# A change to a kernel

A Trainium2 kernel in raw Bass. Each change is traced through the code before it is run; then its result is given, and at the end why.

## The inputs

From the reference program:

~~~python
kernel_name = 'mk_decoder_preln_d1_seqx_r4_682b52'
~~~

The reference program's inputs, by name, type and shape:

~~~text
x: float32 [8, 512, 256]
ctx_1024: float32 [8, 64, 256]
mask_BxSxS2_if1: int32 [8, 512, 64]
L0_attn_w_qkv: float32 [768, 256]
L0_attn_w_out: float32 [256, 256]
L0_xattn_Wq: float32 [256, 256]
L0_xattn_bq: float32 [256]
L0_xattn_Wk: float32 [256, 256]
L0_xattn_bk: float32 [256]
L0_xattn_Wv: float32 [256, 256]
L0_xattn_bv: float32 [256]
L0_xattn_Wo: float32 [256, 256]
L0_xattn_bo: float32 [256]
L0_ffn_Wqkv: float32 [768, 256]
L0_ffn_bqkv: float32 [768]
L0_ffn_Wo: float32 [256, 256]
L0_ffn_bo: float32 [256]
L0_ffn_g1: float32 [256]
L0_ffn_be1: float32 [256]
L0_ffn_g2: float32 [256]
L0_ffn_be2: float32 [256]
L0_ffn_Wg: float32 [8, 256]
L0_ffn_W1: float32 [8, 256, 1024]
L0_ffn_b1: float32 [8, 1024]
L0_ffn_W2: float32 [8, 1024, 256]
L0_ffn_b2: float32 [8, 256]
~~~

## The kernel

This version passes the check below. Parts that the changes do not touch are left out, as marked.

~~~python
from contextlib import ExitStack
import concourse.bass as bass
from concourse import mybir
F32 = mybir.dt.float32
BF16 = mybir.dt.bfloat16
I32 = mybir.dt.int32
U32 = mybir.dt.uint32
ALU = mybir.AluOpType
ACT = mybir.ActivationFunctionType
AX = mybir.AxisListType
P = 128
B, S, D = 8, 512, 256
KD = D // P
TILES = S // P
HEADS, HD = 16, 16
WINDOW, PREFIX = 128, 16
CTX = 64
PAIRS = HEADS // 2
PARTS = 6
SPLIT_ROWS = PARTS * HD
SHIFT_ROWS = SPLIT_ROWS + 2
Q_PARTS = (0, 0, 0, 1, 1, 2)
K_PARTS = (0, 1, 2, 0, 1, 0)
EPS = 1e-5
QK_SCALE = HD ** -0.5
GROUP = 4
GROUPS = HEADS // GROUP
HEAD_COLS = 3 * 256 + 128
GROUP_COLS = GROUP * HEAD_COLS + 256
NEG = -(2.0 ** 30)
NEG_MASK = -(2.0 ** 100)
class Signal:
    def __init__(self, ctx, nc, name, per, ahead=0):
        self.sem = ctx.enter_context(nc.semaphore(name))
        self.per, self.ahead = per, ahead
    def count(self, n, k):
        return n * self.per + (k + self.ahead)
def group_heads(g):
    return range(GROUP * g, GROUP * g + GROUP)
def wait_apart(eng, passed, sem, value):
    eng.wait_ge(sem, value)
    eng.sem_inc(passed.sem, 1)
def layernorm_statistics(nc, dve, x, stats, moments, passed, sig_stats, sig_moments, n):
    for c in range(TILES):
        nc.vector.bn_stats(stats[:, c, :], x[:, c, :]).then_inc(sig_stats.sem, 1)
    wait_apart(dve, passed, sig_stats.sem, sig_stats.count(n, TILES))
    for c in range(TILES):
        nc.vector.bn_aggr(moments[:, c, :], stats[:, c, :]).then_inc(sig_moments.sem, 1)
def layernorm_rstd(nc, pool, moments, veps, eps, half, rstd, sig_moments, sig_veps, sig_rstd, n):
    pool.wait_ge(sig_moments.sem, sig_moments.count(n, TILES))
    nc.gpsimd.tensor_tensor(veps[:, :], moments[:, :, 1], eps, ALU.add).then_inc(sig_veps.sem, 1)
    pool.wait_ge(sig_veps.sem, sig_veps.count(n, 1))
    nc.gpsimd.tensor_tensor(rstd[:, :], veps[:, :], half, ALU.pow).then_inc(sig_rstd.sem, 1)
def layernorm_apply(nc, dve, x, out, moments, rstd, sig_rstd, sig_done, n):
    dve.wait_ge(sig_rstd.sem, sig_rstd.count(n, 1))
    for c in range(TILES):
        nc.vector.tensor_scalar(out[:, c, :], x[:, c, :], moments[:, c, 0:1], rstd[:, c:c + 1],
                                ALU.subtract, ALU.mult).then_inc(sig_done.sem, 1)
CROSS_FILLS = ["s3", "oT0", "oT1", "out0", "out1", "xT2_0", "xT2_1", "q2_0", "q2_1", "shiftT2", "out2_0", "out2_1"]
FILLS = ["xT0", "xT1", "q0", "q1", "s3", "k0", "k1", "oT0", "oT1", "out0", "out1", "v0", "v1", "vg", "xT2_0", "xT2_1",
         "q2_0", "q2_1", "shiftT2", "ctxT", "shiftT", "k2", "v2", "s0", "out2_0", "out2_1", "s1", "s2"]
WINDOW_FILLS = [f for f in FILLS if f not in CROSS_FILLS]
# ... lines 63 to 70 stand in the diff
        def sb(name, shape, dt=F32):
            return ctx.enter_context(nc.sbuf_tensor(name, shape, dt))
        def signal(name, per, ahead=0):
            return Signal(ctx, nc, name, per, ahead)
        def cross_signal(name, per, ahead=0):
            return Signal(ctx, nc, name, per, ahead - per)
        identf = sb("identf", [P, P])
        ident = sb("ident", [P, P], BF16)
        mask_qk = sb("mask_qk", [P, 2, 256], BF16)
        mask_kq = sb("mask_kq", [P, 640], BF16)
        mask_prefix = sb("mask_prefix", [P, 256], BF16)
        prefix_rows = sb("prefix_rows", [P, HEADS])
        ctx_rows = sb("ctx_rows", [P, D])
        w_qkv = sb("w_qkv", [P, KD, 3 * D])
        w_out = sb("w_out", [P, KD, D])
        w_q2 = sb("w_q2", [P, KD, D])
        w_k2 = sb("w_k2", [P, KD, D])
        w_v2 = sb("w_v2", [P, KD, D])
        w_o2 = sb("w_o2", [P, KD, D])
        b_q2 = sb("b_q2", [P, KD])
        b_q2s = sb("b_q2s", [P, KD])
        b_k2 = sb("b_k2", [P, KD])
        b_v2 = sb("b_v2", [P, D])
        b_o2 = sb("b_o2", [P, D])
        half = sb("half", [P, TILES])
        eps = sb("eps", [P, TILES])
        x_in = sb("x_in", [P, TILES, D])
        x_res = sb("x_res", [P, TILES, D])
        stats = sb("stats", [P, TILES, 6])
        moments = sb("moments", [P, TILES, 2])
        veps = sb("veps", [P, TILES])
        rstd = sb("rstd", [P, TILES])
        stats2 = sb("stats2", [P, TILES, 6])
        moments2 = sb("moments2", [P, TILES, 2])
        veps2 = sb("veps2", [P, TILES])
        rstd2 = sb("rstd2", [P, TILES])
        xn = sb("xn", [P, TILES, D])
        xT = sb("xT", [P, KD, S])
        xT2 = xT
        parts = sb("parts", [P, 3, 4, S], BF16)
        rest = sb("rest", [P, 4, S])
        q_rows = sb("q_rows", [SHIFT_ROWS, HEADS, S], BF16)
        k_rows = sb("k_rows", [SHIFT_ROWS, HEADS, S], BF16)
        v_ones = sb("v_ones", [P, TILES, HEADS, 32])
        v_prefix = sb("v_prefix", [P, HEADS, 32])
        top = sb("top", [P, TILES, HEADS])
        top_prefix = sb("top_prefix", [P, 2, HEADS])
        top2 = sb("top2", [P, TILES, HEADS])
        shift = sb("shift", [P, TILES, P], BF16)
        shiftT = sb("shiftT", [P, S], BF16)
        shift2, shiftT2 = shift, shiftT
        probs = sb("probs", [P, 2, GROUP_COLS])
        rden = sb("rden", [P, S])
        sums = sb("sums", [P, 2, S])
        rsum = sb("rsum", [P, 2, TILES, GROUP, 1])
        heads_out = sb("heads_out", [P, TILES, D])
        xn2 = heads_out
        oT = sb("oT", [P, KD, S])
        oT2 = sb("oT2", [P, KD, S])
        x1 = sb("x1", [P, TILES, D])
        ctx_in = sb("ctx_in", [2 * CTX, D])
        mask_in = sb("mask_in", [P, TILES, CTX], I32)
        mask_add = sb("mask_add", [P, TILES, 2, CTX], BF16)
        ctxT = sb("ctxT", [P, KD, 2, CTX])
        k2_parts = sb("k2_parts", [P, 3, KD, CTX], BF16)
        k2_rest = sb("k2_rest", [P, KD, CTX])
        k2_rows = sb("k2_rows", [SHIFT_ROWS, HEADS, CTX], BF16)
        v2 = sb("v2", [P, D])
        v2pair = sb("v2pair", [P, D])
        q2_parts = sb("q2_parts", [P, 3, KD, S], BF16)
        q2_rest = sb("q2_rest", [P, KD, S])
# ... lines 142 to 176 left out
        max_full = signal("max_full", CROSS_MAX + WINDOW_MAX, -CROSS_MAX)
        max_free = signal("max_free", CROSS_MAX + WINDOW_MAX, 2 - CROSS_MAX)
        top_joined = signal("top_joined", 1)
        shift_hi = signal("shift_hi", 1)
        shift_ready = signal("shift_ready", 1)
# ... lines 182 to 219 left out
        def released(n, name):
            by_name = {"vg": (vprefix_ready, 1), "shiftT": (shiftT_ready, 1), "shiftT2": (shiftT2_ready, 1),
# ... lines 222 to 230 left out
        def window_max(n, f):
            if isinstance(n, int) and n == 0:
                return CROSS_MAX + f
            return f if f < MAX_BEFORE else f + CROSS_MAX
        def cross_max(n, f):
            return f if isinstance(n, int) and n == B else MAX_BEFORE + f
# ... lines 237 to 254 left out
        with nc.Block() as block:
            @block.sync
            def _(sp):
# ... lines 258 to 320 left out
                def iteration(n, last):
# ... lines 322 to 342 left out
                    for part in range(2):
                        sp.dma_start(q_rows[SPLIT_ROWS + part:SPLIT_ROWS + part + 1, :, :],
                                     shiftT[part * HEADS:(part + 1) * HEADS, :]).then_inc(shift_stacked.sem, 16)
# ... lines 346 to 363 left out
            def _(pool):
# ... lines 365 to 368 left out
                nc.gpsimd.memset(shift[:, :, :], 0.0).then_inc(consts_set.sem, 1)
# ... lines 370 to 380 left out
                def iteration(n, window=True, cross=True, last=False):
                    if window:
                        low_parts(n, range(4))
                    if cross:
# ... lines 385 to 393 left out
                    if window:
# ... lines 395 to 404 left out
                iteration(0, cross=False)
# ... lines 406 to 408 left out
                iteration(B, window=False)
            @block.vector
            def _(dve):
# ... lines 412 to 430 left out
                def window_maxima(n, fills):
                    for f in fills:
                        maximum(n, window_max(n, f), window_fill, f)
# ... lines 434 to 452 left out
                def shift_parts(n, tops, out, hi, ready):
                    nc.vector.tensor_scalar(out[:, :, 0:HEADS], tops[:, :, :], -1.0, None,
                                            ALU.mult).then_inc(hi.sem, 1)
                    dve.wait_ge(hi.sem, hi.count(n, 1))
                    nc.vector.scalar_tensor_tensor(out[:, :, HEADS:2 * HEADS], tops[:, :, :], -1.0,
                                                   out[:, :, 0:HEADS], ALU.mult, ALU.subtract
                                                   ).then_inc(ready.sem, 1)
                def normalise_heads(n, g):
                    ps = work_take(dve, n, f"s{g}").rearrange("p (c j w) -> p c j w", c=TILES, w=32)
                    k = g + 1 if g < GROUPS - 1 else 0
                    nc.vector.reciprocal(rsum[:, g % 2, :, :, :], ps[:, :, :, HD:HD + 1]).then_inc(sums_recip.sem, 1)
                    dve.wait_ge(sums_recip.sem, sums_recip.count(n, k))
                    cols = slice(GROUP * HD * g, GROUP * HD * (g + 1))
                    nc.vector.tensor_tensor(heads_out[:, :, cols].rearrange("p c (j w) -> p c j w", w=HD), ps[:, :, :, 0:HD],
                                            rsum[:, g % 2, :, :, :].broadcast_to([P, TILES, GROUP, HD]),
                                            ALU.mult).then_inc(heads_ready.sem, 1)
                def normalise_cross(n, tile):
                    dve.wait_ge(probs_used.sem, probs_used.count(n, tile + 1))
                    nc.vector.reciprocal(rden[:, :], ps_out[:, 1, :]).then_inc(out2_recip.sem, 1)
                    dve.wait_ge(out2_recip.sem, out2_recip.count(n, tile + 1))
                    nc.vector.tensor_tensor(oT2[:, tile, :], ps_out[:, 0, :], rden[:, :],
                                            ALU.mult).then_inc(oT2_ready.sem, 1)
                def residual(n, names, base, out, sig):
                    for i, name in enumerate(names):
                        ps = work_take(dve, n, name)
                        nc.vector.tensor_tensor(out[:, 2 * i:2 * i + 2, :], ps.rearrange("p (c d) -> p c d", c=2),
                                                base[:, 2 * i:2 * i + 2, :], ALU.add).then_inc(sig.sem, 1)
                def context_query_rest(n):
                    for tile in range(KD):
                        ps = work_take(dve, n, f"q2_{tile}")
                        dve.wait_ge(q2_hi.sem, q2_hi.count(n, tile + 1))
                        nc.vector.scalar_tensor_tensor(q2_rest[:, tile, :], ps, b_q2s[:, tile:tile + 1], q2_parts[:, 0, tile, :],
                                                       ALU.add, ALU.subtract).then_inc(q2_left.sem, 1)
                def context_key_rest(n):
                    ps = work_take(dve, n, "k2")
                    dve.wait_ge(k2_hi.sem, k2_hi.count(n, KD))
                    for tile in range(KD):
                        nc.vector.scalar_tensor_tensor(k2_rest[:, tile, :], ps[:, tile * CTX:(tile + 1) * CTX],
                                                       b_k2[:, tile:tile + 1], k2_parts[:, 0, tile, :],
                                                       ALU.add, ALU.subtract).then_inc(k2_left.sem, 1)
                def context_values(n):
                    ps = work_take(dve, n, "v2")
                    nc.vector.tensor_tensor(v2[:, :], ps[:, 0:D], b_v2[:, :], ALU.add).then_inc(v2_biased.sem, 1)
                    dve.wait_ge(v2_biased.sem, v2_biased.count(n, 1))
                    nc.vector.tensor_tensor(v2pair[:, :], v2[:, :], ctx_rows[:, :], ALU.mult).then_inc(v2_ready.sem, 1)
                def iteration(n, window=True, cross=True, last=False):
                    if window:
                        split_rest(n, (0, 1))
                    if cross:
                        normalise_heads(n, GROUPS - 1)
                    if window:
                        split_rest(n, (2, 3))
                    if cross:
                        dve.wait_ge(xres_loaded.sem, xres_loaded.count(n, 0))
                        dve.wait_ge(x2_stored.sem, x2_stored.count(n, 0))
                        residual(n, ("out0", "out1"), x_res, x1, x1_ready)
                        dve.wait_ge(x1_ready.sem, x1_ready.count(n, 2))
                        layernorm_statistics(nc, dve, x1, stats2, moments2, passed, ln2_stats, ln2_moments, n)
                        layernorm_apply(nc, dve, x1, xn2, moments2, rstd2, ln2_rstd, ln2_done, n)
                    if window:
                        if isinstance(n, int) and n == 0:
                            dve.wait_ge(consts_loaded.sem, 16 * N_CONST)
                        prefix_values(n)
                    if cross:
                        dve.wait_ge(mask_loaded.sem, mask_loaded.count(n, 0))
                        nc.vector.tensor_scalar(mask_add[:, :, :, :],
                                                mask_in[:, :, :].unsqueeze(2).broadcast_to([P, TILES, 2, CTX]), 0, NEG_MASK,
                                                ALU.is_equal, ALU.mult).then_inc(mask_ready.sem, 1)
                        context_query_rest(n)
                    if window:
                        window_maxima(n, range(MAX_BEFORE))
# ... lines 524 to 530 stand in the diff
                        dve.wait_ge(top_joined.sem, top_joined.count(n, 1))
# ... lines 532 to 539 stand in the diff
                        normalise_heads(n, 0)
                    if cross:
                        residual(n, ("out2_0", "out2_1"), x1, x1, x2_ready)
                    if window:
                        normalise_heads(n, 1)
                        if not last:
                            ln_first(n + 1)
                        normalise_heads(n, 2)
                dve.wait_ge(consts_set.sem, 7)
                dve.sem_inc(max_free.sem, 2)
                dve.sem_inc(x2_stored.sem, 16)
                ln_first(0)
                iteration(0, cross=False)
                with dve.Fori(1, B - 1) as n:
                    iteration(n)
                iteration(B - 1, last=True)
                iteration(B, window=False)
            @block.scalar
            def _(act):
                def copy_out(n, name, sig, pieces):
                    ps = work_take(act, n, name)
                    for out, src in pieces(ps):
                        nc.scalar.activation(out, src, ACT.Copy).then_inc(sig.sem, 1)
                def high_parts(n, tiles):
                    for j in tiles:
                        ps = work_take(act, n, ("q0", "q1", "k0", "k1")[j])
                        nc.scalar.activation(parts[:, 0, j, :], ps, ACT.Copy,
                                             scale=QK_SCALE if j < 2 else 1.0).then_inc(part_hi.sem, 1)
                    for j in tiles:
                        act.wait_ge(part_rest.sem, part_rest.count(n, j + 1))
                        nc.scalar.activation(parts[:, 1, j, :], rest[:, j, :], ACT.Copy).then_inc(part_mid.sem, 1)
                def shift_rows(n, name, out, sig):
                    ps = work_take(act, n, name)
                    nc.scalar.activation(out[:, :], ps.bitcast(BF16)[:, 0:S], ACT.Copy).then_inc(sig.sem, 1)
                def exps(n, user, fills):
                    act.wait_ge(probs_used.sem, probs_used.count(n, user - 1))
                    for f, (lo, width) in fills:
                        act.wait_ge(exp_full.sem, exp_full.count(n, f + 1))
                        nc.scalar.activation(probs[:, user % 2, lo:lo + width], ps_exp[:, f % 2, 0:width],
                                             ACT.Exp).then_inc(exp_done.sem, 1)
                def group_sums(n, g):
                    act.wait_ge(probs_used.sem, probs_used.count(n, CROSS_SUMS + g + 1))
                    if not (isinstance(n, int) and n == 0 and g < 2):
                        act.wait_ge(heads_ready.sem, heads_ready.count(n, g - 1))
                    nc.scalar.activation(sums[:, g % 2, :], ps_out[:, g % 2, :], ACT.Copy).then_inc(sums_ready.sem, 1)
                def cross_exps(n, tile, pairs):
                    exps(n, tile, [(4 * tile + j, (512 * j, 512)) for j in pairs])
                def iteration(n, window=True, cross=True):
                    if window:
                        for k in range(KD):
                            copy_out(n, f"xT{k}", xT_ready, lambda ps: [(xT[:, k, :], ps)])
                    if window:
                        high_parts(n, (0, 1))
                        high_parts(n, (2, 3))
                    if cross:
                        for k in range(KD):
                            copy_out(n, f"oT{k}", oT_ready, lambda ps: [(oT[:, k, :], ps)])
                    if window:
                        for i in range(2):
                            copy_out(n, f"v{i}", v_ready, lambda ps: [
                                (v_ones[:, 2 * i:2 * i + 2, :, 0:HD], ps.rearrange("p (c h w) -> p c h w", c=2, w=HD))])
                    if cross:
                        for k in range(KD):
                            copy_out(n, f"xT2_{k}", xT2_ready, lambda ps: [(xT2[:, k, :], ps)])
                        for tile in range(KD):
                            ps = work_take(act, n, f"q2_{tile}")
                            nc.scalar.activation(q2_parts[:, 0, tile, :], ps, ACT.Identity,
                                                 bias=b_q2s[:, tile:tile + 1]).then_inc(q2_hi.sem, 1)
                        for tile in range(KD):
                            act.wait_ge(q2_left.sem, q2_left.count(n, tile + 1))
                            nc.scalar.activation(q2_parts[:, 1, tile, :], q2_rest[:, tile, :], ACT.Copy).then_inc(q2_mid.sem, 1)
                        shift_rows(n, "shiftT2", shiftT2, shiftT2_ready)
                        cross_exps(n, 0, range(4))
                        cross_exps(n, 1, range(EARLY_PAIRS - 4))
                    if window:
                        copy_out(n, "ctxT", ctxT_ready, lambda ps: [
                            (ctxT[:, :, :, :].rearrange("p k r c -> p (k r c)"), ps[:, 0:KD * P])])
                        shift_rows(n, "shiftT", shiftT, shiftT_ready)
                    if cross:
                        cross_exps(n, 1, range(EARLY_PAIRS - 4, 4))
                    if window:
                        ps = work_take(act, n, "k2")
                        for tile in range(KD):
                            nc.scalar.activation(k2_parts[:, 0, tile, :], ps[:, tile * CTX:(tile + 1) * CTX], ACT.Identity,
                                                 bias=b_k2[:, tile:tile + 1]).then_inc(k2_hi.sem, 1)
                        for g in range(GROUPS):
                            cols = [(HEAD_COLS * j + o, w) for j in range(GROUP) for o, w in ((0, 512), (512, 384))]
                            exps(n, CROSS_SUMS + g, list(enumerate(cols + [(GROUP * HEAD_COLS, 256)], CROSS_EXP + 9 * g)))
                            if g == 0:
                                act.wait_ge(k2_left.sem, k2_left.count(n, KD))
                                nc.scalar.activation(k2_parts[:, 1, :, :], k2_rest[:, :, :], ACT.Copy).then_inc(k2_mid.sem, 1)
                            else:
                                group_sums(n, g - 1)
                        group_sums(n, GROUPS - 1)
                act.wait_ge(consts_set.sem, 7)
                act.sem_inc(exp_done.sem, 2)
                iteration(0, cross=False)
                act.wait_ge(consts_set.sem, 9)
                with act.Fori(1, B) as n:
                    iteration(n)
                iteration(B, window=False)
            @block.tensor
            def _(pe):
                def features(n):
                    for k in range(KD):
                        ps = work_claim(pe, n, f"xT{k}")
                        pe.wait_ge(ln_done.sem, ln_done.count(n, TILES))
                        for c in range(TILES):
                            mm = nc.tensor.transpose(ps[:, c * P:(c + 1) * P], xn[:, c, k * P:(k + 1) * P], identf[:, :])
                        mm.then_inc(work_full.sem, 1)
                def queries_or_keys(n, tiles):
                    pe.wait_ge(xT_ready.sem, xT_ready.count(n, KD))
                    for j in tiles:
                        ps = work_claim(pe, n, ("q0", "q1", "k0", "k1")[j])
                        for k in range(KD):
                            mm = nc.tensor.matmul(ps, w_qkv[:, k, j * P:(j + 1) * P], xT[:, k, :],
                                                  start=(k == 0), stop=(k == KD - 1))
                        mm.then_inc(work_full.sem, 1)
                def values(n):
                    for i in range(2):
                        ps = work_claim(pe, n, f"v{i}")
                        for c in (2 * i, 2 * i + 1):
                            for k in range(KD):
                                mm = nc.tensor.matmul(ps[:, (c % 2) * D:(c % 2 + 1) * D], xT[:, k, c * P:(c + 1) * P],
                                                      w_qkv[:, k, 2 * D:3 * D], start=(k == 0 and c % 2 == 0),
                                                      stop=(k == KD - 1), skip_group_check=True)
                        mm.then_inc(work_full.sem, 1)
                def prefix_values(n):
                    ps = work_claim(pe, n, "vg")
                    for r in range(GROUP):
                        for k in range(KD):
                            mm = nc.tensor.matmul(ps[32 * r:32 * r + 32, 0:D], xT[:, k, 0:32], w_qkv[:, k, 2 * D:3 * D],
                                                  start=(k == 0), stop=(k == KD - 1), skip_group_check=True)
                    mm.then_inc(work_full.sem, 1)
                def max_claim(n, f):
                    pe.wait_ge(max_free.sem, max_free.count(n, f - 1))
                    return ps_max[:, f % 2, :]
                def window_scores(n, f):
                    if f < 4:
                        c, j, heads, width, mask = 0, f, 4, P, mask_qk[:, 1, P:2 * P]
                    else:
                        c = 1 if f < 12 else 2 + (f - 12) // 9
                        j = f - 4 if f < 12 else (f - 12) % 9
                        heads, width, mask = 2, 2 * P, mask_qk[:, min(c, 2) - 1, :]
                    q0 = c * P
                    ps = max_claim(n, window_max(n, f))
                    if j < HEADS // heads:
                        nc.tensor.matmul(ps.rearrange("p (h k) -> p h k", h=heads), ident[:, :],
                                         mask.unsqueeze(1).broadcast_to([P, heads, width]),
                                         start=True, stop=False, skip_group_check=True)
                        for i in range(heads):
                            h = heads * j + i
                            mm = nc.tensor.matmul(ps[:, i * width:(i + 1) * width], q_rows[0:SPLIT_ROWS, h, q0:q0 + P],
                                                  k_rows[0:SPLIT_ROWS, h, q0 + P - width:q0 + P], start=False,
                                                  stop=True, skip_group_check=True)
                    else:
                        for h in range(HEADS):
                            mm = nc.tensor.matmul(ps[:, h * PREFIX:(h + 1) * PREFIX], q_rows[0:SPLIT_ROWS, h, q0:q0 + P],
                                                  k_rows[0:SPLIT_ROWS, h, 0:PREFIX], start=(h == 0), stop=True,
                                                  skip_group_check=True)
                    mm.then_inc(max_full.sem, 1)
                def shift_transposes(n, name, src, ready):
                    ps = work_claim(pe, n, name)
                    pe.wait_ge(ready.sem, ready.count(n, 1))
                    for c in range(TILES):
                        mm = nc.tensor.transpose(ps.bitcast(BF16)[:, c * P:(c + 1) * P], src[:, c, :], ident[:, :])
                    mm.then_inc(work_full.sem, 1)
# ... lines 707 to 777 left out
                def source_features(n):
                    ps = work_claim(pe, n, "ctxT")
                    pe.wait_ge(ctx_loaded.sem, ctx_loaded.count(n, 32))
                    for k in range(KD):
                        mm = nc.tensor.transpose(ps[:, k * P:(k + 1) * P], ctx_in[:, k * P:(k + 1) * P], identf[:, :])
                    mm.then_inc(work_full.sem, 1)
# ... lines 784 to 808 left out
                        for k in range(KD):
                            mm = nc.tensor.matmul(ps, w_q2[:, k, tile * P:(tile + 1) * P], xT2[:, k, :],
                                                  start=(k == 0), stop=(k == KD - 1))
                        mm.then_inc(work_full.sem, 1)
                def context_scores(n):
                    pe.wait_ge(mask_ready.sem, mask_ready.count(n, 1))
                    pe.wait_ge(k2_loaded.sem, k2_loaded.count(n, 0))
                    pe.wait_ge(q2_loaded.sem, q2_loaded.count(n, 16 * PARTS))
                    for f in range(CROSS_MAX):
                        tile, c = f // TILES, f % TILES
                        ps = max_claim(n, cross_max(n, f))
                        nc.tensor.matmul(ps.rearrange("p (h k) -> p h k", h=8), ident[:, :],
                                         mask_add[:, c, 0, :].unsqueeze(1).broadcast_to([P, 8, CTX]),
                                         start=True, stop=False, skip_group_check=True)
                        for j in range(8):
                            mm = nc.tensor.matmul(ps[:, j * CTX:(j + 1) * CTX], q2_rows[0:SPLIT_ROWS, 8 * tile + j, c * P:(c + 1) * P],
                                                  k2_rows[0:SPLIT_ROWS, 8 * tile + j, :], start=False, stop=True,
                                                  skip_group_check=True)
                        mm.then_inc(max_full.sem, 1)
                def context_shifted(n, i):
                    if i == 0:
                        pe.wait_ge(shift2_stacked.sem, shift2_stacked.count(n, 32))
                    ps = exp_claim(n, i)
                    for c in range(TILES):
                        nc.tensor.matmul(ps[:, c * P:(c + 1) * P], mask_add[:, c, :, :].rearrange("p r k -> p (r k)"),
                                         ident[:, :], start=(c == 0), stop=False, skip_group_check=True)
                    for odd in range(2):
                        mm = nc.tensor.matmul(ps[CTX * odd:CTX * odd + CTX, :], k2_rows[:, 2 * i + odd, :], q2_rows[:, 2 * i + odd, :],
                                              start=False, stop=True, skip_group_check=True)
                    mm.then_inc(exp_full.sem, 1)
                def context_values(n, tile, side):
                    if side == 0:
                        if tile == 0:
                            pe.wait_ge(v2_ready.sem, v2_ready.count(n, 0))
                        if tile == 0:
                            pe.wait_ge(sums_ready.sem, sums_ready.count(n, 0))
                        else:
                            pe.wait_ge(oT2_ready.sem, oT2_ready.count(n, 1))
                        pe.wait_ge(exp_done.sem, exp_done.count(n, 4 * tile + 4))
                    for j in range(GROUP):
                        w = slice(32 * (4 * tile + j), 32 * (4 * tile + j) + 32)
                        mm = nc.tensor.matmul(ps_out[32 * j:32 * j + 32, side, :],
                                              v2pair[:, w] if side == 0 else ctx_rows[:, 0:32],
                                              probs[:, tile, 512 * j:512 * j + 512],
                                              start=True, stop=True, skip_group_check=True)
                    if side == 1:
                        mm.then_inc(probs_used.sem, 1)
                def iteration(n, window=True, cross=True):
                    if window:
                        features(n)
                        queries_or_keys(n, (0, 1))
                    if cross:
                        sums_transposes(n, GROUPS - 1)
                    if window:
                        queries_or_keys(n, (2, 3))
                    if cross:
                        heads_transposes(n)
                        output(n, ("out0", "out1"), oT, w_out, oT_ready)
                    if window:
                        values(n)
                        prefix_values(n)
                    if cross:
                        context_features(n)
                        context_queries(n)
                    if window:
                        if isinstance(n, int) and n == 0:
                            pe.wait_ge(consts_loaded.sem, 16 * N_CONST)
                        pe.wait_ge(rows_loaded.sem, rows_loaded.count(n, 16 * 12))
                        for f in range(MAX_BEFORE):
                            window_scores(n, f)
# ... lines 879 to 906 stand in the diff
                        for j in range(GROUP + 1):
                            window_shifted(n, 0, j)
                            if cross and j < 2:
                                context_values(n, 1, j)
                    elif cross:
                        for side in range(2):
                            context_values(n, 1, side)
                    if window:
                        for j in range(GROUP + 1):
                            window_shifted(n, 1, j)
                            window_values(n, 0, j)
                        for j in range(GROUP + 1):
                            window_shifted(n, 2, j)
                            window_values(n, 1, j)
                            if j == 1:
                                sums_transposes(n, 0)
                    if cross:
                        output(n, ("out2_0", "out2_1"), oT2, w_o2, oT2_ready)
                    if window:
                        for j in range(GROUP + 1):
                            window_shifted(n, 3, j)
                            window_values(n, 2, j)
                            if j == 0:
                                sums_transposes(n, 1)
                        for j in range(GROUP + 1):
                            window_values(n, 3, j)
                            if j == 1:
                                sums_transposes(n, 2)
                pe.wait_ge(first_loaded.sem, 16 * (1 + KD))
                pe.sem_inc(probs_used.sem, 2)
                iteration(0, cross=False)
                with pe.Fori(1, B) as n:
                    iteration(n)
                iteration(B, window=False)
N_CONST = 7 + 5 + 4
REGION = B * S + P
SPARE_TILES = 10
ROW = 2 * D + 4
NO_TOKEN = float(1 << 20)
E, DF = 8, 1024
KF = DF // P
MH, MD = 4, 64
M_SCALE = MD ** -0.5
POS = 16
NGROUPS = S // (TILES * POS)
STEPS = B * S // P + E
TABLE = STEPS + 2
ROUTE_FILLS = ["out0", "out1", "yT0", "yT1", "logits", "ranks", "totals"]
MIX_FILLS = ["xT0", "xT1", "q0", "q1", "out0", "out1", "k0", "k1", "v0", "v1", "yT0", "yT1", "logits",
             "shiftT", "ranks", "totals"]
MIX_WORK = [f for f in MIX_FILLS if f not in ROUTE_FILLS]
def mixing_constants(ctx, nc, t):
    shapes = {
        "identf": ([P, P], F32, "c_identity"), "ident": ([P, P], BF16, "c_identity16"),
        "mask_pos": ([P, P], BF16, "c_mask_pos"),
        "sel_head": ([P, MH, P], BF16, "c_sel_head"),
        "before": ([P, P], BF16, "c_before"),
        "descending": ([P, E], F32, "c_descending"),
        "region0": ([P, E], F32, "c_region0"),
        "token0": ([P, TILES], F32, "c_token0"),
        "tile_rows": ([P, 64], F32, "c_tile_rows"),
        "upto": ([P, E * E], F32, "c_upto"),
        "steps": ([P, TABLE], F32, "c_steps"),
        "w_qkv": ([P, KD, 3 * D], F32, "m_w_qkvT"), "w_o": ([P, KD, D], F32, "m_w_oT"), "w_g": ([P, KD, E], F32, "m_w_gT"),
        "b_q": ([P, KD], F32, "m_b_q"), "b_k": ([P, KD], F32, "m_b_k"), "b_v": ([P, D], F32, "m_b_v"),
        "b_o": ([P, D], F32, "m_b_o"), "g1": ([P, D], F32, "m_g1"), "be1": ([P, D], F32, "m_be1"),
    }
    consts, loads = {}, []
    for name, (shape, dt, src) in shapes.items():
        tensor = consts[name] = ctx.enter_context(nc.sbuf_tensor("m_" + name, shape, dt))
# ... lines 977 to 985 left out
def mixing_program(nc, t, mem, consts, keep):
    ctx = ExitStack()
    with ctx:
# ... lines 989 to 1017 left out
        shift = sb("m_shift", [P, TILES, P], BF16)
        shiftT = sb("m_shiftT", [P, S], BF16)
# ... lines 1020 to 1074 left out
        shift_ready = signal("m_shift_ready", 1)
# ... lines 1076 to 1103 left out
        def released(n, name):
            kind, k = name.rstrip("01"), int(name[-1]) if name[-1] in "01" else 0
            sig, count = {
                "xT": (xT_ready, k + 1), "q": (q_ready, k + 1), "k": (k_ready, 2 * k + 2), "v": (v_ready, k + 1),
                "shiftT": (shiftT_ready, 1), "out": (mixed_ready, k + 1), "yT": (yT_ready, k + 1),
# ... lines 1109 to 1129 left out
        with nc.Block() as block:
# ... lines 1131 to 1171 left out
            def _(pool):
                nc.gpsimd.memset(half[:, :], -0.5).then_inc(consts_set.sem, 1)
                nc.gpsimd.memset(eps[:, :], EPS).then_inc(consts_set.sem, 1)
                nc.gpsimd.memset(shift[:, :, :], 0.0).then_inc(consts_set.sem, 1)
# ... lines 1176 to 1223 left out
            def _(dve):
# ... lines 1225 to 1242 left out
                def shift_parts(n):
                    dve.wait_ge(max_free.sem, max_free.count(n, TILES))
                    nc.vector.tensor_scalar(shift[:, :, 0:MH], top[:, :, :], -1.0, None, ALU.mult).then_inc(shift_hi.sem, 1)
                    dve.wait_ge(shift_hi.sem, shift_hi.count(n, 1))
                    nc.vector.scalar_tensor_tensor(shift[:, :, MH:2 * MH], top[:, :, :], -1.0, shift[:, :, 0:MH],
                                                   ALU.mult, ALU.subtract).then_inc(shift_ready.sem, 1)
# ... lines 1249 to 1373 left out
            def _(act):
                def iteration(n, work=True, route=True):
# ... lines 1376 to 1393 left out
                    if work:
                        ps = work_take(act, n, "shiftT")
                        nc.scalar.activation(shiftT[:, :], ps.bitcast(BF16)[:, 0:S], ACT.Copy).then_inc(shiftT_ready.sem, 1)
# ... lines 1397 to 1407 left out
            def _(pe):
# ... lines 1409 to 1446 left out
                def shift_transposes(n):
                    ps = work_claim(pe, n, "shiftT")
                    pe.wait_ge(shift_ready.sem, shift_ready.count(n, 1))
                    for c in range(TILES):
                        mm = nc.tensor.transpose(ps.bitcast(BF16)[:, c * P:(c + 1) * P], shift[:, c, :], ident[:, :])
                    mm.then_inc(work_full.sem, 1)
                def shifted(n, c):
# ... lines 1454 to 1461 left out
                    for h in range(MH):
                        mm = add(ps[:, h * P:(h + 1) * P], sel_head[:, h, :], shiftT[:, c * P:(c + 1) * P])
# ... lines 1464 to 1517 left out
                def iteration(n, work=True, route=True):
# ... lines 1519 to 1532 left out
                    if work:
                        shift_transposes(n)
# ... lines 1535 to 1846 left out
~~~

## The check

Each version is built for the chip and then run in the instruction-level simulator with its race detector on. The run must end, and the outputs must be finite and agree with the reference within bounds. A version can fail by a data race, a semaphore race, a deadlock, NaN or inf, wrong values, a read of memory that it has not written, or a refusal by the build. The simulator fills memory that was never written with NaN and refuses most reads of bytes that still belong to an earlier tile.

## Change 1, to the kernel above

~~~diff
--- before.py
+++ after.py
@@ -63,8 +63,8 @@
 CROSS_MAX, WINDOW_MAX = 2 * TILES, 30
 CROSS_EXP, WINDOW_EXP = PAIRS, 9 * GROUPS
 CROSS_SUMS, WINDOW_SUMS = KD, GROUPS
-EARLY_PAIRS = 4
-MAX_BEFORE, MAX_BETWEEN = 20, 6
+EARLY_PAIRS = 5
+MAX_BEFORE, MAX_BETWEEN, MAX_SUMMED, MAX_NORMALISED = 12, 18, 22, 24
 def attention_program(nc, t, mem, later_loads):
     ctx = ExitStack()
     with ctx:
@@ -524,7 +524,11 @@
                     if cross:
                         context_maxima(n)
                     if window:
-                        window_maxima(n, range(MAX_BEFORE, WINDOW_MAX))
+                        window_maxima(n, range(MAX_BEFORE, MAX_NORMALISED))
+                    if cross:
+                        normalise_cross(n, 0)
+                    if window:
+                        window_maxima(n, range(MAX_NORMALISED, WINDOW_MAX))
                         dve.wait_ge(max_free.sem, max_free.count(n, CROSS_MAX + WINDOW_MAX))
                         nc.vector.tensor_tensor(top[:, 2:4, :], top[:, 2:4, :], top_prefix[:, :, :],
                                                 ALU.max).then_inc(top_joined.sem, 1)
@@ -532,8 +536,7 @@
                         shift_parts(n, top, shift, shift_hi, shift_ready)
                         context_key_rest(n)
                     if cross:
-                        for tile in range(KD):
-                            normalise_cross(n, tile)
+                        normalise_cross(n, 1)
                         dve.wait_ge(x1b_ready.sem, x1b_ready.count(n, 1))
                     if window:
                         context_values(n)
@@ -879,28 +882,36 @@
                     if cross:
                         context_scores(n)
                     if window:
-                        for f in range(MAX_BEFORE, MAX_BEFORE + MAX_BETWEEN // 2):
+                        for f in range(MAX_BEFORE, (MAX_BEFORE + MAX_BETWEEN) // 2):
                             window_scores(n, f)
                     if cross:
                         shift_transposes(n, "shiftT2", shift2, shift2_ready)
                     if window:
-                        for f in range(MAX_BEFORE + MAX_BETWEEN // 2, MAX_BEFORE + MAX_BETWEEN):
+                        for f in range((MAX_BEFORE + MAX_BETWEEN) // 2, MAX_BETWEEN):
                             window_scores(n, f)
-                    for i in range(EARLY_PAIRS):
+                    for i in range(MAX_SUMMED - MAX_BETWEEN):
                         if cross:
                             context_shifted(n, i)
                         if window:
-                            window_scores(n, MAX_BEFORE + MAX_BETWEEN + i)
-                    if window:
-                        source_features(n)
+                            window_scores(n, MAX_BETWEEN + i)
                     if cross:
                         for side in range(2):
                             context_values(n, 0, side)
                     if window:
-                        shift_transposes(n, "shiftT", shift, shift_ready)
+                        source_features(n)
+                        for f in range(MAX_SUMMED, MAX_NORMALISED):
+                            window_scores(n, f)
+                    if cross:
+                        for i in range(4, EARLY_PAIRS):
+                            context_shifted(n, i)
+                    if window:
+                        for f in range(MAX_NORMALISED, WINDOW_MAX):
+                            window_scores(n, f)
                     if cross:
                         for i in range(EARLY_PAIRS, PAIRS):
                             context_shifted(n, i)
+                    if window:
+                        shift_transposes(n, "shiftT", shift, shift_ready)
                     if window:
                         source_kv(n)
                         pe.wait_ge(shift_stacked.sem, shift_stacked.count(n, 32))
~~~

### Trace

1. The hunks, in order.
   - Constants: EARLY_PAIRS 4→5, MAX_BEFORE 20→12. MAX_BETWEEN becomes an absolute index (18), and MAX_SUMMED=22 and MAX_NORMALISED=24 are new. This touches the numbering of `max_full`/`max_free` through `window_max` and `cross_max`. It also touches the scalar engine's split of `cross_exps`.
   - Vector, first hunk: the maxima after `context_maxima` are split at 24, with `normalise_cross(n, 0)` between them. It reads `ps_out`, writes `rden` and `oT2`, and waits on `probs_used`.
   - Vector, second hunk: only `normalise_cross(n, 1)` stays at the old place.
   - Tensor hunk: new order of `window_scores`, `context_shifted`, `context_values(n, 0, ·)`, `source_features` and `shift_transposes(n, "shiftT", ...)`. It touches `ps_max`, `ps_exp`, `ps_out` and the work banks.
   - The scalar program's text does not change, but its ranges use EARLY_PAIRS.

2. Does the max ring keep one order on both engines? In a middle trip, n=1, the tensor engine issues window fills 0..11, then the eight cross fills in `context_scores`. Window 12, 13, 14 follow from `range(12, 15)`, then 15, 16, 17 from `range(15, 18)`. The loop `for i in range(MAX_SUMMED - MAX_BETWEEN)` runs i=0..3 and issues 18..21. After that come 22, 23 and 24..29. All thirty appear once and ascending.
   The ring index is f for f<12, 12+f for cross, and f+8 for the rest: 0..11, 12..19, 20..37. The vector engine takes `range(MAX_BEFORE)`, `context_maxima`, 12..23 and 24..29, the same order. For n=0, `CROSS_MAX + f` does not depend on MAX_BEFORE. For n=B, `cross_max` returns f, the only user. The numbering agrees.

3. Can the moved `normalise_cross(n, 0)` stall the max ring? It waits `probs_used.count(n, 1)`, met when `context_values(n, 0, 1)` completes. The tensor engine issues that after window 21. The vector engine reaches it after maximum 23, whose scores are issued after `context_values(n, 0, ·)`. For windows up to 25 the tensor engine wants `max_free` only for older maxima, such as 22 before claiming 24, and the vector engine has already done them. This does not deadlock.
   Its reads of `ps_out` banks 0 and 1 follow the increment attached to the last side-1 matmul. Tile 1's `context_values` waits `oT2_ready.count(n, 1)` before overwriting those banks. `rden` is rewritten for tile 1 only after the second `probs_used` count. The chain 0 → tile-1 matmuls → 1 is ordered.

4. Does `context_values(n, 0, 0)` find its inputs? It waits `exp_done.count(n, 4)`, which covers exps 0..3. The scalar engine issues those in `cross_exps(n, 0, range(4))`, and the tensor engine has already issued `context_shifted` 0..3. `v2_ready.count(n, 0)` and `sums_ready.count(n, 0)` refer to the preceding trip's work. It can proceed.

5. Is shared `shift`, which is also `shift2`, overwritten too early? The vector engine's window `shift_parts` comes after maximum 29. Those scores are issued on the tensor engine after the shiftT2 transposes, and the Trainium skill's tensor engine page states that matmuls start and complete in program order. The transposes have therefore read `shift`. For `shiftT`, the tensor engine's shiftT transposes come after `context_shifted(n, 0)`, which waits `shift2_stacked.count(n, 32)`. The DMA has read the old rows. Nothing is lost here.

6. Does the work-bank order still match FILLS? FILLS has `"shiftT2", "ctxT", "shiftT", "k2", "v2"`. The tensor engine claims shiftT2, then ctxT in `source_features`, then shiftT, then k2 in `source_kv`. The order is kept, and the scalar engine takes shiftT2, ctxT, shiftT, k2 likewise.

7. Does the new position of the shiftT transposes agree with the scalar engine's exp order? With EARLY_PAIRS=5 the scalar engine runs:
   - `shift_rows(n, "shiftT2", ...)`;
   - `cross_exps(n, 0, range(4))`, fills 0..3;
   - `cross_exps(n, 1, range(1))`, fill 4;
   - the ctxT copy;
   - `shift_rows(n, "shiftT", shiftT, shiftT_ready)`, which begins with `work_take(act, n, "shiftT")`;
   - only then `cross_exps(n, 1, range(1, 4))`, fills 5, 6, 7.

   The tensor engine runs ctxT, window 22 and 23, `context_shifted` 4, window 24..29, `context_shifted` 5, 6, 7, and only then `shift_transposes(n, "shiftT", ...)`.

8. How many exp buffers are there? `exps` reads `ps_exp[:, f % 2, 0:width]`, and the scalar engine primes with `act.sem_inc(exp_done.sem, 2)`. There are two slots with two initial credits. `exp_claim` stands in lines left out. These two lines fix what a claim needs: fill f reuses the slot of f-2 and must wait until exp f-2 is done.
   - Fill 5 needs exp 3: done.
   - Fill 6 needs exp 4: the scalar engine does it before the ctxT copy, and fill 4 is issued by then.
   - Fill 7 needs exp 5: the scalar engine does it only after `shift_rows(n, "shiftT", ...)`.

9. Does the cycle close? The scalar engine stands at the shiftT `work_take`, waiting for the `work_full` increment attached to the last shiftT transpose. The tensor engine stands at `exp_claim(n, 7)`, waiting for exp 5. It cannot reach the shiftT transposes, because engine queues do not reorder past a wait of their own stream. The scalar engine cannot reach exp 5, because its queue is strict FIFO by the Trainium skill's PSUM page. Each waits for the other.
   Could another engine supply the credit? `exp_done` is incremented only in `exps` and by the initial `act.sem_inc` among the printed lines. Before the change the tensor engine issued shiftT before `context_shifted(n, 4..7)`, so the scalar order with shiftT ahead of exps 5 to 7 ended.

10. Which trips meet it? n=0 runs with `cross=False`: there are no cross exps and shiftT is reached. The first trip of `pe.Fori(1, B)` has window and cross both on and stalls there. n=B has `window=False`, with no shiftT, but is never reached. The vector engine would wait in turn, at `context_key_rest` for `work_take(dve, n, "k2")`, which the stalled tensor engine never fills.

11. Is anything met sooner? No operand, shape or allocation changes. The moved accesses in steps 3 to 5 are ordered by waits, some of them in lines left out, and no race was found. The weight falls on steps 8 and 9. The cycle does not depend on timing: it arises at n=1 on every schedule, given two exp slots. If the unseen `exp_claim` were weaker, it would be a race, but the two credits speak against that. The forecast is a hang in the first full trip, with the tensor engine at the eighth cross fill and the scalar engine at shiftT.

Verdict before the run: it deadlocks (chance of passing: 3 in 100).

### Result

The version deadlocked.

~~~text
DeadlockException: Deadlock detected!
simulate(): machine quiescent with 19 timeline(s) still parked — deadlock:
  Core 0: ACT waits for PE, PE waits for ACT.
  The program has branches, so an instruction said to be still to come may never run.
  Core 0: ACT is stuck at I-1491 (Activation, kernel.py:576): work_full (Sem118) is 36 and must be >= 37. PE I-2226 (Matmult, kernel.py:651) adds 1 on each pass of its loop, and PE is stuck in that loop at I-2744; 39 more instructions would add to it.
  Core 0: PE is s
~~~

## Trying a fix

Step 9 found it. ACT's `work_full` is 36 and needs 37: 16 fills of n=0 plus 21 up to `shiftT` at n=1. The text is cut at PE. A repair must run exps 5 to 7 before `shift_rows` of `shiftT`; moving that line keeps the changed PE order.

~~~diff
--- before.py
+++ after.py
@@ -618,8 +618,8 @@
                         copy_out(n, "ctxT", ctxT_ready, lambda ps: [
                             (ctxT[:, :, :, :].rearrange("p k r c -> p (k r c)"), ps[:, 0:KD * P])])
+                    if cross:
+                        cross_exps(n, 1, range(EARLY_PAIRS - 4, 4))
+                    if window:
                         shift_rows(n, "shiftT", shiftT, shiftT_ready)
-                    if cross:
-                        cross_exps(n, 1, range(EARLY_PAIRS - 4, 4))
-                    if window:
                         ps = work_take(act, n, "k2")
                         for tile in range(KD):
~~~

After the ctxT copy the scalar engine runs exp 5, which frees the slot for fill 7, and the tensor engine then reaches the shiftT transposes. The work order ctxT, shiftT, k2 and the exp order stay. The write of `shiftT` still follows `shift2_stacked` through the tensor engine. The remaining risk is a left-out wait, likely on the sync or pool engine, that does not suit the moved tensor work; it weighs little. Chance of passing: 89 in 100.

The patched version passed the check.

The run confirms that the cycle is gone; the patched version was not run on a chip. It cures the fault; that fill 7 needs exp 5 rests on the left-out `exp_claim`. "A repair must run exps 5 to 7" is too strong: exp 5 alone would do, or the shiftT transposes ahead of `context_shifted` 5 to 7. Given up is the shiftT copy's place ahead of exps 5 to 7.

## Why change 1 failed

The rule comes from the code: two in-order instruction streams that exchange two resources may take them in different orders only as far as the free slots allow. The scalar engine takes exp 4 before the ctxT copy and the tensor engine issues them the other way round, which the slots allow. Before the change the tensor engine issued shiftT before `context_shifted` 4 to 7, the scalar engine's own order.

A chip would hang too: the waits are in the program, and the Trainium skill's debugging page lists unsatisfiable semaphore waits as a cause of hangs. Not run there.

The trace in hindsight. Steps 7 to 9 decided it, and they hold. Step 10's first full trip is borne out by the count in the message.

Step 8 rested on the left-out `exp_claim`, inferring its need from `f % 2` and the two primed credits. The message shows PE waiting for ACT, and the pass after only the scalar order was changed fits that reading; the exact fill is not shown. The stall of the vector engine in step 10 is not shown either. The trace named no second fault, and none showed in the patched version, which has the same tensor order.

To carry over. When a change moves a claim past others on one engine, write out the order in which each partner engine drains both rings, and check that no claim waits for a slot which the partner releases only behind an item that this engine fills later.
